# A change to a kernel

A Trainium2 kernel in Tile. Each change is traced through the code before it is run; then its result is given, and at the end why.

## The inputs

The reference program's inputs, by name, type and shape:

~~~text
x: float32 [2, 256, 256]
ctx_1024: float32 [2, 4096, 256]
mask_BxS2_bk0: bool [2, 4096]
mask_BxS2_ik0: int32 [2, 4096]
L0_xattn_Wq: float32 [256, 256]
L0_xattn_bq: float32 [256]
L0_xattn_Wk: float32 [256, 256]
L0_xattn_bk: float32 [256]
L0_xattn_Wv: float32 [256, 256]
L0_xattn_bv: float32 [256]
L0_xattn_Wo: float32 [256, 256]
L0_xattn_bo: float32 [256]
L0_attn_scale1: float32 [256]
L0_attn_scale2: float32 [256]
L0_attn_gamma: float32 [256]
L0_attn_qkv_w: float32 [768, 256]
L0_attn_proj_w: float32 [256, 256]
L0_attn_proj_b: float32 [256]
L0_attn_conv1_w: float32 [512, 256]
L0_attn_conv1_b: float32 [512]
L0_attn_conv2_w: float32 [256, 512]
L0_attn_conv2_b: float32 [256]
L0_ffn_w1_w: float32 [1024, 256]
L0_ffn_w1_s: float32 [1024]
L0_ffn_w2_w: float32 [1024, 256]
L0_ffn_w2_s: float32 [1024]
L0_ffn_h1_w: float32 [1024, 1024]
L0_ffn_h1_s: float32 [1024]
L0_ffn_h2_w: float32 [1024, 1024]
L0_ffn_h2_s: float32 [1024]
L0_ffn_w3_w: float32 [256, 1024]
L0_ffn_w3_s: float32 [256]
L1_xattn_Wq: float32 [256, 256]
L1_xattn_bq: float32 [256]
L1_xattn_Wk: float32 [256, 256]
L1_xattn_bk: float32 [256]
L1_xattn_Wv: float32 [256, 256]
L1_xattn_bv: float32 [256]
L1_attn_Wq: float32 [256, 256]
L1_attn_Wk: float32 [256, 256]
L1_attn_Wv: float32 [256, 256]
L1_attn_gamma: float32 [1]
L1_ffn_gate_w: float32 [8, 256]
L1_ffn_w_gate: float32 [8, 128, 256]
L1_ffn_w_up: float32 [8, 128, 256]
L1_ffn_w_down: float32 [8, 256, 128]
L2_xattn_Wq: float32 [256, 256]
L2_xattn_bq: float32 [256]
L2_xattn_Wk: float32 [256, 256]
L2_xattn_bk: float32 [256]
L2_xattn_Wv: float32 [256, 256]
L2_xattn_bv: float32 [256]
L2_attn_W_k: float32 [256, 256]
L2_attn_W_v: float32 [256, 256]
L2_attn_W_o: float32 [256, 256]
L2_ffn_router_w: float32 [256, 8]
L2_ffn_router_b: float32 [8]
L2_ffn_routed_w1: float32 [8, 256, 128]
L2_ffn_routed_w3: float32 [8, 256, 128]
L2_ffn_routed_w2: float32 [8, 128, 256]
L2_ffn_shared_w1: float32 [2, 256, 128]
L2_ffn_shared_w3: float32 [2, 256, 128]
L2_ffn_shared_w2: float32 [2, 128, 256]
L3_xattn_q_w: float32 [256, 256]
L3_xattn_q_b: float32 [256]
L3_xattn_k_w: float32 [256, 256]
L3_xattn_k_b: float32 [256]
L3_xattn_v_w: float32 [256, 256]
L3_xattn_v_b: float32 [256]
L3_attn_Wq: float32 [256, 256]
L3_attn_Wk: float32 [256, 256]
L3_attn_Wv: float32 [512, 256]
L3_attn_Wg: float32 [512, 256]
L3_attn_Wo: float32 [256, 512]
L3_attn_gnorm_w: float32 [128]
L3_ffn_wq: float32 [256, 256]
L3_ffn_bq: float32 [256]
L3_ffn_wk: float32 [256, 256]
L3_ffn_bk: float32 [256]
L3_ffn_wv: float32 [256, 256]
L3_ffn_bv: float32 [256]
L3_ffn_wo: float32 [256, 256]
L3_ffn_bo: float32 [256]
L3_ffn_ln1_g: float32 [256]
L3_ffn_ln1_b: float32 [256]
L3_ffn_ln2_g: float32 [256]
L3_ffn_ln2_b: float32 [256]
L3_ffn_wr: float32 [256, 8]
L3_ffn_w1: float32 [8, 256, 1024]
L3_ffn_b1: float32 [8, 1024]
L3_ffn_w2: float32 [8, 1024, 256]
L3_ffn_b2: float32 [8, 256]
~~~

## The kernel

This version passes the check below. Parts that the changes do not touch are left out, as marked.

~~~python
from contextlib import ExitStack, contextmanager
import numpy as np
import concourse.bacc as bacc
import concourse.bass as bass
import concourse.tile as tile
from concourse import mybir
from concourse.bass_utils import run_bass_kernel_spmd
F32 = mybir.dt.float32
F32R = mybir.dt.float32r
U8 = mybir.dt.uint8
I32 = mybir.dt.int32
AF = mybir.ActivationFunctionType
ALU = mybir.AluOpType
AX = mybir.AxisListType
PSUM = bass.MemoryType.PSUM
DRAM = bass.MemoryType.DRAM
P = 128
B, S, D, L = 2, 256, 256, 4096
NTOK = B * S
NT = NTOK // P
HEADS, HD = 16, 16
STRIP = 32
GRP = 4
SLOT = 1024
BIG = 1.0e30
# ... lines 26 to 32 left out
def _slots():
    s = []
    def slot(*parts):
# ... lines 36 to 160 left out
def _consts():
    p = np.arange(P)
    eye = np.eye(P, dtype=np.float32)
    tri = (p[:, None] <= p[None, :]).astype(np.float32)
    diag = (p[:, None] // HD == p[None, :] // HD).astype(np.float32)
    slot = np.broadcast_to(p.astype(np.float32), (P, P))
    first = np.broadcast_to(8.0 - np.arange(8, dtype=np.float32), (P, 8))
    half = np.arange(2)[None, :, None] * 8 + (p // HD)[:, None, None]
# ... lines 169 to 189 left out
    at, places = 0, {}
# ... lines 191 to 197 left out
def host_arrays(a):
    w = np.zeros((len(SLOTS), P, SLOT), np.float32)
    for i, parts in enumerate(SLOTS):
        at = 0
        for _, r, n, layout in parts:
# ... lines 203 to 208 left out
    ctx = a["ctx_1024"].reshape(B * L, D)
# ... lines 210 to 221 left out
    def __init__(self, h, l, both=None):
        self.h, self.l, self.both = h, l, both
    def __getitem__(self, at):
        return Pair(self.h[at], self.l[at])
    def rearrange(self, *a, **k):
        return Pair(self.h.rearrange(*a, **k), self.l.rearrange(*a, **k))
# ... lines 228 to 230 left out
class Lane:
    def __init__(self, top, name, side):
        self.top, self.name, self.side = top, name, side
        self.tc, self.nc, self.ins = top.tc, top.nc, top.ins
        self.sm = top.ctx.enter_context(self.tc.tile_pool(name=f"{name}sm", bufs=2))
        self.n, self.flip = 0, 0
        self.mm_tags, self.mm_turn = ["mm"], 0
        self.score_tags, self.score_turn = ["mm"], 0
    def t(self, pool, shape, tag, dt=F32, **k):
        self.n += 1
        return pool.tile(shape, dt, tag=tag, name=f"{self.name}{tag}_{self.n}", **k)
    def t2(self, pool, shape, tag, **k):
        both = self.t(pool, [shape[0], 2] + list(shape[1:]), tag, F32R, **k)
        return Pair(both[:, 0], both[:, 1], both)
    @contextmanager
    def pool(self, name, **k):
        with self.tc.tile_pool(name=f"{self.name}{name}", side=self.side, **k) as pool:
            yield pool
    def mm(self):
        self.mm_turn = (self.mm_turn + 1) % len(self.mm_tags)
        return self.t(self.ps, [P, 512], self.mm_tags[self.mm_turn])
    def mm2(self):
        return self.mm().rearrange("p (a n) -> p a n", a=2)
    @staticmethod
    def slot(name):
        return next((i, s) for i, s in enumerate(SLOTS) if s[0][0] == name)
    def weights(self, *names):
        wraw, wp = self.wraw, self.wp
        i, parts = self.slot(names[0])
        assert tuple(x[0] for x in parts) == names
        used = sum(r * n for _, r, n, _ in parts)
        raw = self.t(wraw, [P, SLOT], "wr")[:, :used]
        self.nc.sync.dma_start(raw, self.ins["w"][i, :, :used])
        w = self.t2(wp, [P, SLOT], "w")[:, :used]
        self.split(w, raw, lo=self.top.w_lo())
        got, at = [], 0
        for _, r, n, _ in parts:
            got.append([w[:, at + k * n : at + (k + 1) * n] for k in range(r)])
            at += r * n
# ... lines 270 to 276 stand in the diff
        at = COL_AT[name][0] + i
        return self.top.cols[:, at : at + n]
    def row(self, name, pool, tag=None):
        at, n = ROW_AT[name]
        r = self.t(pool, [P, n], tag or f"row_{name}", bufs=1)
        self.nc.sync.dma_start(r, self.ins["rows"][0:1, at : at + n].to_broadcast([P, n]))
        return r
    def const(self, pool, name):
        at, n = CONST_AT[name]
        c = self.t(pool, [P, n], f"c_{name}", bufs=1)
        self.nc.sync.dma_start(c, self.ins["consts"][:, at : at + n])
        return c
    def copy(self, out, in_):
        self.flip ^= 1
        if self.flip:
            self.nc.vector.tensor_copy(out, in_)
        else:
            self.nc.scalar.copy(out, in_)
    def split(self, dst, src, bias=None, scale=None, lo=None):
        nc = self.nc
        if scale is not None:
            nc.scalar.activation(dst.h, src, AF.Copy, scale=scale)
            nc.vector.scalar_tensor_tensor(dst.l, src, scale, dst.h, ALU.mult, ALU.subtract)
        elif bias is not None:
            nc.scalar.activation(dst.h, src, AF.Identity, bias=bias)
            nc.vector.scalar_tensor_tensor(dst.l, src, bias, dst.h, ALU.add, ALU.subtract)
        else:
            nc.scalar.copy(dst.h, src)
            if lo is nc.gpsimd:
                lo.tensor_tensor(dst.l, src, dst.h.bitcast(F32), ALU.subtract)
            else:
                nc.vector.tensor_sub(dst.l, src, dst.h)
    def mm3(self, out, a, b, start, stop):
        for i, (x, y) in enumerate(((a.h, b.h), (a.h, b.l), (a.l, b.h))):
            self.nc.tensor.matmul(out, lhsT=x, rhs=y, start=start and i == 0, stop=stop and i == 2)
# ... lines 312 to 335 left out
    def transpose2(self, x, c):
        ps = self.mm2()
        for a in range(2):
            for i in range(2):
                self.nc.tensor.transpose(ps[:, a, i * P : (i + 1) * P], x[:, i, (c + a) * P : (c + a + 1) * P], self.top.eye)
        return ps
# ... lines 342 to 359 left out
        ps = self.mm2()
# ... lines 361 to 365 left out
        ps = self.mm2()
# ... lines 367 to 372 left out
        ps = self.proj_t(w, xT, 0)
# ... lines 374 to 382 left out
    def add_rows(self, x, row, pool, tag="xb"):
        xb = self.t(pool, [P, 2, D], tag, bufs=1)
        self.nc.gpsimd.tensor_tensor(xb, x, self.pair(row), ALU.add)
        return xb
    def dram(self, shape, name):
        return self.t(self.top.dram, shape, name)
    ADD = 3 * HD
    def to_dram(self, pair, dst):
        self.nc.sync.dma_start(dst.rearrange("r m p n -> p r m n"), pair.both.bitcast(F32))
    def rows_from(self, x, at, n, src, step=1):
        to = x[at : at + step * (n - 1) + 1 : step].bitcast(F32)
        self.nc.sync.dma_start(to, src.bitcast(F32) if src.dtype == F32R else src)
    def stack(self, x, src, heads, parts, at=0, step=1):
        for i, r in enumerate(parts):
            part = src[r].rearrange("m (h d) n -> d (m h) n", d=HD)
            self.rows_from(x, at + i * HD * step, HD, part[:, heads, :], step)
    KEYS, QUERIES = (0, 0, 1), (0, 1, 0)
    def stack_tile(self, pool, tag, n, ones=(), heads=GRP):
        x = self.t(pool, [P, heads, n], tag, F32R, bufs=1)
        self.nc.gpsimd.memset(x.bitcast(F32), 0.0)
        for at, k in ones:
            for j in range(0, heads, GRP):
                self.rows_from(x[:, j : j + GRP, :].rearrange("p j n -> p (j n)"), at, k, self.top.fill_d[:k, : GRP * n])
        return x
    def shift_rows(self, mp, nm, qs, step=1):
        nc, n = self.nc, nm.shape[2]
        both = self.t(self.sm, [P, 2, 2, n], f"sh_both{n}", F32R)
        nc.vector.tensor_copy(both[:, :, 0, :], nm)
        nc.vector.tensor_sub(both[:, :, 1, :], nm, both[:, :, 0, :].bitcast(F32))
        both = both.bitcast(F32)
        ps = self.mm()
# ... lines 414 to 417 left out
        for q, at in qs:
# ... lines 419 to 428 left out
    def mh_values(self, p, v, acc, start, stop, after=None):
# ... lines 430 to 437 left out
    def mh_finish(self, g, acc, o, full=True):
# ... lines 439 to 446 left out
        ps = self.mm()
# ... lines 448 to 462 left out
class Perceiver:
    def __init__(self, ctx, tc, ins, out):
        self.ctx, self.tc, self.nc, self.ins, self.out = ctx, tc, tc.nc, ins, out
# ... lines 466 to 468 left out
        self.dram = pool("dram", bufs=1, space=DRAM)
# ... lines 470 to 476 left out
    UN = 512
    CK = 256
    JOIN = 4
    def x_queries(self, xp, n, x):
        k, nc = self.a, self.nc
        pre, scale = f"x{n}", (1.0 / 16.0, 1.0, 4.0)[n]
        wq, wk = k.weights(f"{pre}.wq", f"{pre}.wk")
        qkT = self.x.t2(xp, [P, 2, S], "qkT", bufs=2)
        qb, fill = (self.x.t(self.x.sm, [P, 2], tag) for tag in ("qb", "fill"))
# ... lines 486 to 502 left out
    def xattn_mean(self, xp, n, b, queries):
# ... lines 504 to 506 left out
        qkT, qb, fill = queries
# ... lines 508 to 512 left out
        for u in range(n_u):
            v = u % self.JOIN
            if v == 0:
                nm = [k.t(k.sm, [P, self.JOIN], f"nm{q}") for q in range(2)]
                su = [k.t(k.sm, [P, self.JOIN], f"su{q}") for q in range(2)]
                ou = [k.t(xp, [P, self.JOIN, D], f"ou{q}", bufs=1) for q in range(2)]
            if masked:
                gone = k.t(xp, [P, self.UN], "gone", U8, bufs=2)
# ... lines 521 to 524 left out
            for h in range(n_h):
                at = b * L + u * self.UN + h * self.CK
                for got, name in ((kx, "kx"), (vx, "vx")):
                    both = k.t(xp, [P, 2, 2, self.CK], name, F32R, bufs=self.KV_BUFS[name])
                    got.append(Pair(both[:, 0], both[:, 1]))
                    d = self.ctx_d[at // self.CK]
                    if n == 0 or name == "vx":
                        raw = k.t(xp, [P, 2, self.CK], "raw", bufs=4)
# ... lines 533 to 541 left out
            for q in range(2):
# ... lines 543 to 556 left out
                acc = k.mm()[:, :D]
# ... lines 558 to 565 left out
        ps = k.mm2()
        for q in range(2):
            _, total, o = joined[q]
# ... lines 569 to 592 left out
        nc.vector.reduce_sum(total, se, axis=AX.X)
# ... lines 594 to 603 left out
    def xattn(self, xp, n, b, x, queries):
# ... lines 605 to 608 left out
        if n == 0:
            wv, wo = k.weights("x0.wv", "x0.wo")
            xb = k.add_rows(x, k.row("x0.bo", xp, "bias"), xp, "xn")
            oT = k.proj_t_split(wv, oT, xp, "pT", bias="x0.bv", bufs=2)
            w = wo
        else:
            (w,) = k.weights(f"{pre}.wv")
            xb = k.add_rows(x, k.row(f"{pre}.bv", xp, "bias"), xp, "xn")
# ... lines 617 to 651 left out
    def l0_attn(self, b, x):
        k, nc = self.a, self.nc
        wq, proj = k.weights("a0.q", "a0.proj")
# ... lines 655 to 657 left out
        with k.pool("a0", bufs=1) as ap:
            xn, xr = k.layernorm(x, ap, second=("xr", D / self.RMS**2, 0.0))
            diag = k.const(ap, "diag")
            gamma, bp, b2 = (k.row(f"a0.{r}", ap) for r in ("gamma", "bp", "b2"))
# ... lines 662 to 664 left out
            xb = k.add_rows(xn, bp, ap)
# ... lines 666 to 691 left out
            for i in range(2):
# ... lines 693 to 696 left out
                den = k.t(k.sm, [P, 2, 8], "den")
# ... lines 698 to 712 left out
            hf = k.t(ap, [P, 4, S], "vx")
# ... lines 714 to 719 left out
            base = k.t(ap, [P, 2, D], "kx")
# ... lines 721 to 727 left out
    def l0_ffn(self, b, x):
        k, nc = self.a, self.nc
        w1, w2 = [None, None], [None, None]
# ... lines 731 to 733 left out
        with k.pool("f0", bufs=2) as fp:
            xnT = k.transposed(k.layernorm(x, fp), fp, "xnT")
            h = k.t2(fp, [P, 8, S], "h")
            for m in range(0, 8, 2):
                psg = k.proj_t(w1[m // 4], xnT, m % 4)
# ... lines 739 to 745 left out
            for name in ("h1", "h2"):
                h2 = k.t2(fp, [P, 8, S], "h")
# ... lines 748 to 764 left out
    def tanh_half(self, g, ps, m=None):
# ... lines 766 to 772 left out
    def l1_attn(self, b, x):
        k, nc = self.a, self.nc
        wq, wk = k.weights("a1.wq", "a1.wk")
        (wv,) = k.weights("a1.wv")
        with k.pool("a1", bufs=1) as ap:
# ... lines 778 to 780 left out
            fT = k.proj_t_split(wq, xnT, ap, "fT")
            gT = k.proj_t_split(wk, xnT, ap, "gT")
            h = k.t2(ap, [P, 2, D], "h")
            k.split(h, k.proj(wv, xnT))
            base = k.t(ap, [P, 2, D], "base")
            nc.gpsimd.tensor_tensor(base, x, xn, ALU.add)
            out = self.new_x(b)
            ps = k.proj([fT[:, c, :] for c in range(2)], gT)
            nm = k.t(k.sm, [P, 2], "nm2")
            nc.vector.tensor_reduce(nm, ps, axis=AX.X, op=ALU.max, negate=True)
            p = k.t(ap, [P, 2, S], "p")
            su = k.t(k.sm, [P, 2], "su2")
            for t in range(2):
                nc.scalar.activation(p[:, t, :], ps[:, t, :], AF.Exp, bias=nm[:, t : t + 1], accum_out=su[:, t : t + 1])
            ri = k.t(k.sm, [P, 2], "ri2")
            nc.vector.reciprocal(ri, su)
            pT = k.transposed(p, ap, "pT")
            pso = k.proj([h[:, s, :] for s in range(2)], pT)
            u = k.t(ap, [P, 2, D], "u")
            for t in range(2):
                nc.vector.tensor_scalar(u[:, t, :], pso[:, t, :], ri[:, t : t + 1], gamma, ALU.mult, ALU.mult)
            nc.gpsimd.tensor_tensor(out, u, base, ALU.add)
        return out
    def logits(self, xnT, gate, bias=None, nt=2):
        k = self.a
        w = k.col(gate, 0, 16).rearrange("p (c e) -> p c e", c=2)
        ps = k.mm()[:, : nt * 8].rearrange("p (t e) -> p t e", t=nt)
        for i in range(nt):
            for c in range(2):
                self.nc.tensor.matmul(ps[:, i, :], lhsT=xnT[:, c, i * P : (i + 1) * P], rhs=w[:, c, :], start=c == 0, stop=c == 1)
        lg = k.t(k.sm, [P, nt, 8], f"lg{nt}")
        if bias is None:
            self.nc.vector.tensor_copy(lg, ps)
        else:
            self.nc.vector.tensor_add(lg, ps, bias.unsqueeze(1).to_broadcast([P, nt, 8]))
        return lg
# ... lines 817 to 823 stand in the diff
        at = k.t(k.sm, [P, nt, 8], f"fm{nt}_at")
        nc.vector.tensor_tensor(at, v, self.wide(mx), ALU.is_equal)
# ... lines 826 to 840 stand in the diff
        ps = k.mm()
        for i in range(2):
            nc.tensor.transpose(ps[0:8, i * P : (i + 1) * P], g[:, i, :], self.eye)
        row = k.t(fp, [8, S], "grow", bufs=1)
        nc.vector.tensor_scalar(row, ps[0:8, :S], 0.5, None, ALU.mult)
        d = k.dram([1, 8 * S], f"gates{k.n}")
        nc.sync.dma_start(d.rearrange("a (e n) -> (a e) n", e=8), row)
        out = k.t(fp, [P, 8, S], "gates", bufs=1)
        for e in range(0, 8, 4):
            at = slice(e * S, (e + 4) * S)
            nc.sync.dma_start(out[:, e : e + 4, :].rearrange("p e n -> p (e n)"), d[:, at].to_broadcast([P, 4 * S]))
        return out
    def glu(self, fp, h, wg, wu, xT, m, gate=None):
        k, nc = self.a, self.nc
        psg = k.proj_t(wg, xT, m)
        g = k.t(fp, [P, 2, S], "g")
        self.tanh_half(g, psg)
        psu = k.proj_t(wu, xT, m)
        u = k.t(fp, [P, 2, S], "u")
        if gate is None:
            nc.vector.scalar_tensor_tensor(u, psu, 0.5, g, ALU.mult, ALU.mult)
        else:
            nc.gpsimd.tensor_tensor(g, g, gate, ALU.mult)
            nc.vector.tensor_mul(u, psu, g)
        k.split(h, u)
    def experts_weights(self, g, u, d):
        k = self.a
        wg, wu = [None, None], [None, None]
        for i in range(2):
            (wg[i],) = k.weights(f"{g}.{i}")
            (wu[i],) = k.weights(f"{u}.{i}")
        return wg, wu, lambda: k.weights(f"{d}.0")[0] + k.weights(f"{d}.1")[0]
    def l1_ffn(self, b, x):
        k, nc = self.a, self.nc
        wg, wu, wd = self.experts_weights("f1.wg", "f1.wu", "f1.wd")
        with k.pool("f1", bufs=2) as fp:
            xn = k.layernorm(x, fp)
            xf = k.t(fp, [P, 2, S], "xf", bufs=1)
            k.copy(xf, k.transpose2(xn, 0))
            top, hot = self.first_max(self.logits(xf, "f1.gate"), "a")
# ... lines 881 to 894 left out
    def l2_attn(self, b, x):
        k, nc = self.a, self.nc
        wk, wv = k.weights("a2.wk", "a2.wv")
        (wo,) = k.weights("a2.wo")
        with k.pool("a2", bufs=1) as ap:
# ... lines 900 to 903 left out
            ks = [k.stack_tile(ap, f"k{i}", S, [(k.ADD, 2)]) for i in range(2)]
            qs = [k.stack_tile(ap, f"q{i}", S, [(k.ADD + 2, 2)]) for i in range(2)]
# ... lines 906 to 934 left out
            for g in range(4):
# ... lines 936 to 941 left out
                acc = k.mm()
# ... lines 943 to 955 left out
    def l2_ffn(self, b, x):
# ... lines 957 to 959 left out
        w1, w3, w2 = self.experts_weights("f2.w1", "f2.w3", "f2.w2")
        with k.pool("f2", bufs=2) as fp:
# ... lines 962 to 964 left out
            lg = self.logits(xf, "f2.gate", bias=br)
            v1, hot1 = self.first_max(lg, "a")
            v2, hot2 = self.first_max(self.without(lg, hot1), "b")
# ... lines 968 to 973 left out
            g2 = k.t(k.sm, [P, 2], "g2")
# ... lines 975 to 977 left out
            h2 = k.t(k.sm, [P, 2, 8], "gh")
            nc.vector.tensor_mul(h2, hot2, self.wide(g2))
            nc.vector.tensor_add(g8, g8, h2)
            gates = self.along(fp, g8)
            h = k.t2(fp, [P, 10, S], "h", bufs=1)
            self.glu(fp, h[:, 0:2, :], s1, s3, xnT, 0)
            for e in range(0, 8, 2):
                self.glu(fp, h[:, 2 + e : 4 + e, :], w1[e // 4], w3[e // 4], xnT, e % 4, gates[:, e : e + 2, :])
            out = self.new_x(b)
            nc.vector.tensor_add(out, k.proj([s2[0], s2[1]] + w2(), h), x)
# ... lines 988 to 992 left out
    def x3_tiles(self, at):
        k, nc = self.x, self.nc
        flat = lambda x: x.rearrange("p j n -> p (j n)")
        tile = lambda tag, n: k.t(self.early if at < self.N_C else self.late, [P, GRP, n], tag, F32R, bufs=1)
        row = 2 * (k.ADD + 1)
        i, c = divmod(at, self.N_C)
        if c == 0 and i < self.Q_SETS:
            q = [tile(f"q{i}{h}", S) for h in range(2)]
            for h in range(2):
                nc.gpsimd.memset(q[h].bitcast(F32), 0.0)
                k.rows_from(flat(q[h]), row - 2 + h, 1, self.fill_d[:1, : GRP * S])
            self.x3_q.append(q)
        if at < self.RING:
            x = tile(f"k{at}", 512)
            k.rows_from(flat(x), row, P - row, self.fill_d[: P - row])
            self.x3_k.append(x)
        return self.x3_q[i % self.Q_SETS], self.x3_k[at % self.RING]
    def masks(self):
        k, nc = self.a, self.nc
        with k.pool("mask", bufs=1) as mp:
            mi = k.t(mp, [B * L // P, P], "mi", I32)
            nc.sync.dma_start(mi, self.ins["drop"].rearrange("b (k p) -> (b k) p", p=P))
            mf = k.t(mp, [B * L // P, P], "mf")
            nc.vector.tensor_scalar(mf, mi, 0.0, -BIG, ALU.is_gt, ALU.mult)
            nc.sync.dma_start(self.md.rearrange("b (k p) -> (b k) p", p=P), mf)
# ... lines 1018 to 1024 stand in the diff
    def x3_queries(self, b, x):
        k = self.a
        (wq,) = k.weights("x3.wq")
        with k.pool("x3q", bufs=1) as ap:
            xnT = k.transposed(k.layernorm(x, ap), ap, "xnT")
            k.to_dram(k.proj_t_split(wq, xnT, ap, "qT", bias="x3.bq"), self.q_d[b])
    def l3_xattn(self, xs):
        k, nc = self.x, self.nc
        n_c = self.N_C
        n = B * GRP * n_c
        state, out, full = {}, {}, []
        def place(at):
            i, c = divmod(at, n_c)
            b, g = divmod(i, GRP)
            return b, g, c, i
        def max_steps(at, k=k):
            b, g, c, i = place(at)
            g4 = slice(GRP * g, GRP * g + GRP)
            q4, k4 = self.x3_tiles(at)
            if c == 0:
                for h in range(2):
                    if i >= self.Q_SETS:
                        k.rows_from(q4[h].rearrange("p j n -> p (j n)"), h + 2 * (k.ADD + 1), 2, self.fill_d[4:6, : GRP * S], 2)
                    k.stack(q4[h], self.q_d[b], g4, k.QUERIES, h, 2)
                state[i] = q4, k.t(self.early, [P, 2, GRP, 2 * n_c], "pm", bufs=2), []
            q4, pm, ks = state[i]
            for at_row, n_row, src in ((0, HD, self.kh_d), (2 * HD, HD, self.kh_d), (4 * HD, HD + 1, self.kl_d)):
                to = k4[at_row : at_row + 2 * n_row].rearrange("p j n -> p (j n)").bitcast(F32)
                nc.sync.dma_start(to, src[b, 2 * c : 2 * c + 2, :, g4, :].rearrange("h d j n -> d h (j n)"))
            ks.append(k4)
            for h in range(2):
                for j in range(GRP):
                    for t in range(2):
                        ps = k.mm()
                        nc.tensor.matmul(ps, lhsT=q4[h][:, j, t * P : (t + 1) * P], rhs=k4[:, j, :], start=True, stop=True)
                        nc.vector.reduce_max(pm[:, t, j, 2 * c + h : 2 * c + h + 1], ps, axis=AX.X)
                        yield
            if c == n_c - 1:
                nm = k.t(k.sm, [P, 2, GRP], "sh_nm")
# ... lines 1064 to 1066 left out
        def used():
            last = None
            for at in range(n):
                b, g, c, i = place(at)
                for h in range(2):
                    for t in range(4):
                        yield at
                        q4, _, ks = state[i]
# ... lines 1075 to 1083 left out
        def finish(p, b, g, c, h, t, after):
# ... lines 1085 to 1090 left out
            v, acc = state["v"], state["acc"]
# ... lines 1092 to 1104 left out
        for at in range(n_c):
# ... lines 1106 to 1109 left out
        bv = k.row("x3.bv", xp)
        k.mh_tiles(xp)
        yield 1, None
        for at in range(n_c, ahead):
# ... lines 1114 to 1116 left out
        for at in used():
# ... lines 1118 to 1125 left out
    def a3_weights(k):
        w = k.weights("a3.wq", "a3.wqs") + k.weights("a3.wk", "a3.wks")
        return w + k.weights("a3.wv") + k.weights("a3.wg")
    def l3_attn(self, k, b, x, w=None):
        nc = self.nc
        wq, wqs, wk, wks, wv, wg, *wo = w or self.a3_weights(k)
        with k.pool("a3", bufs=1) as ap:
# ... lines 1133 to 1148 left out
            for i in range(2):
                for w, dst in ((wv, v), (wg, gg)):
# ... lines 1151 to 1155 left out
                    else:
                        self.tanh_half(dst[:, i, :], ps)
            (wo,) = wo or k.weights("a3.wo")
            nc.gpsimd.tensor_scalar(gn, gn, 0.5, None, ALU.mult)
            gw = gn.unsqueeze(1).to_broadcast([P, 4, P])
            for i in range(2):
                g4 = gg[:, i, :].rearrange("p (h n) -> p h n", h=4)
                nc.gpsimd.tensor_tensor(g4, g4, gw, ALU.mult)
            on = k.t(ap, [P, 2, 512], "on")
            aT = k.t(ap, [P, 4, 2, S], "aT")
            for h in range(4):
                r0, c = 64 * (h % 2), h // 2
                ps = k.mm2()
# ... lines 1169 to 1172 left out
            for t in range(2):
                ps = k.mm().rearrange("p (h n) -> p h n", h=4)
# ... lines 1175 to 1180 left out
                nc.vector.reduce_sum(ss, sq, axis=AX.X)
                nc.vector.tensor_scalar(ss, ss, 1.0 / P, 1e-5, ALU.mult, ALU.add)
                rs = k.t(k.sm, [P, 4], "rs3")
                k.power(rs, ss)
                u = k.t(ap, [P, 4, P], "uo")
                nc.vector.tensor_mul(u, ps, rs.unsqueeze(2).to_broadcast([P, 4, P]))
                nc.gpsimd.tensor_tensor(on[:, t, :], u.rearrange("p h n -> p (h n)"), gg[:, t, :], ALU.mult)
            onT = k.transposed(on, ap, "c_decay", n=4)
            out = self.new_x(b)
            nc.vector.tensor_add(out, k.proj(wo, onT), x)
        return out
    F3_MAX = 8
    def f3_tiles(self, k, ap):
        nc = self.nc
# ... lines 1195 to 1202 stand in the diff
        nc = self.nc
        wq, wk, wv, wo = w
        with k.pool("f3a", bufs=1) as ap:
            xn, hn = k.layernorm(x, ap, second=("hn", 1 + 1e-5, 1e-10))
            qs, ks, v = tiles
            bv, bo, g2, c2 = rows
            hT = k.transposed(hn, ap, "hT", scale="f3.g1", bias="f3.c1")
            q_d, k_d = (k.dram([2, 2, P, S], f"f3{x}{b}") for x in "qk")
            for i, (w, bias, d) in enumerate(((wq, "f3.bq", q_d), (wk, "f3.bk", k_d))):
                k.to_dram(k.proj_t_split(w, hT, ap, f"qkT{i}", bias=bias, bufs=1), d)
            ps = k.proj(wv, hT)
            for t in range(2):
                nc.vector.tensor_add(v[:, t, :, :HD], ps[:, t, :].rearrange("p (h d) -> p h d", d=HD), bv.rearrange("p (h d) -> p h d", d=HD))
            o = k.t(ap, [P, 2, D], "hTs")
            k.stack(qs, q_d, slice(0, HEADS), k.QUERIES)
            k.stack(ks, k_d, slice(0, HEADS), k.KEYS)
            for g in range(0, HEADS, self.F3_MAX):
                nm = k.t(k.sm, [P, 2, self.F3_MAX], "sh_nm8")
                for t in range(2):
                    for a in range(0, self.F3_MAX, 2):
                        ps = k.mm2()
                        for j in range(2):
                            nc.tensor.matmul(ps[:, j, :], lhsT=qs[:, g + a + j, t * P : (t + 1) * P], rhs=ks[:, g + a + j, :], start=True, stop=True)
                        nc.vector.tensor_reduce(nm[:, t, a : a + 2], ps, axis=AX.X, op=ALU.max, negate=True)
                k.shift_rows(ap, nm, [(qs[:, g : g + self.F3_MAX, :], k.ADD)])
            for g in range(0, HEADS, GRP):
                acc = k.mm()
                ps = [k.mh_scores(ap, lambda j: ks[:, g + j, t * P : (t + 1) * P], lambda j: qs[:, g + j, :], 0.25) for t in range(2)]
                for t in range(2):
                    k.mh_values(ps[t], lambda j: v[:, t, g + j, :], acc, t == 0, t == 1)
                k.mh_finish(g // GRP, acc, o)
            xb = k.add_rows(xn, bo, ap, "hn")
            oT = k.transposed(o, ap, "hT")
            y = k.t(ap, [P, 2, D], "hTs")
            nc.vector.tensor_add(y, k.proj(wo, oT), xb)
            base, h2 = out
            nc.gpsimd.tensor_tensor(base, x, y, ALU.add)
# ... lines 1240 to 1358 stand in the diff
    def psum(self, lane, **tags):
        with self.tc.tile_pool(name=f"{lane.name}ps{lane.n}", bufs=1, space=PSUM, side=lane.side) as pool:
            lane.ps = PoolTags(pool, tags)
            yield
    def run(self):
        nc, a, x = self.nc, self.a, self.x
        self.eye = a.const(self.fix, "eye")
        xb = [self.new_x(b) for b in range(B)]
        for b in range(B):
            nc.sync.dma_start(xb[b], self.ins["x"][b * S : (b + 1) * S, :].rearrange("(t p) d -> p t d", p=P))
        self.cols = a.t(self.fix, [P, NCOL], "cols")
        nc.sync.dma_start(self.cols, self.ins["cols"])
        self.first = a.const(self.fix, "first")
        self.mhalf = a.t(self.fix, [P, 4], "mhalf")
        nc.gpsimd.memset(self.mhalf, -0.5)
        self.w1h, self.w12 = a.t(self.fix, [P, 8], "w1h"), a.t(self.fix, [P, 8], "w12")
        nc.vector.tensor_scalar(self.w1h, a.col("f0.w1", 0, 8), 0.5, None, ALU.mult)
        nc.vector.tensor_mul(self.w12, self.w1h, a.col("f0.w2", 0, 8))
        self.ctx_d = a.dram([B * L // self.CK, P, 2, 2, self.CK], "ctx_d")
        self.q_d = a.dram([B, 2, 2, P, S], "q_d")
        self.kh_d = a.dram([B, L // 512, HD, HEADS, 512], "kh_d")
# ... lines 1380 to 1387 stand in the diff
                xb[b] = stage(b, xb[b])
            if n == 2:
                self.x3_queries(b, xb[b])
            else:
                xq[b] = self.x_queries(xp, n + 1, xb[b])
        a.p_bufs = 2
        x.p_bufs, x.score_tags = 3, ["s"]
        with ExitStack() as wa:
            a.wraw = wa.enter_context(a.pool("wraw", bufs=2))
            a.wp = wa.enter_context(a.pool("w", bufs=4))
            with self.psum(x, mm=3, s=2), ExitStack() as early:
                self.x3_q, self.x3_k = [], []
                l3 = self.l3_xattn(xb)
                with self.psum(a, mm=3), x.pool("wraw", bufs=1) as x.wraw, x.pool("w", bufs=2) as x.wp, x.pool("x", bufs=1) as xp:
                    xq = {0: self.x_queries(xp, 0, xb[0])}
# ... lines 1403 to 1408 stand in the diff
                            next(l3)
                        xb[1] = self.xattn(xp, n, 1, xb[1], xq[1])
                        if n < 2:
                            af(n, 1)
                            xb[0] = self.xattn(xp, n + 1, 0, xb[0], xq[0])
                with self.psum(a, mm=2, acc=1), x.pool("x3", bufs=2) as self.late:
                    for b, y in l3:
                        if y is None:
# ... lines 1417 to 1449 stand in the diff
    def tile(self, shape, dt, tag, name):
        return self.pool.tile(shape, dt, tag=tag, name=name, bufs=self.bufs[tag])
def kernel(**inputs):
    arrays = host_arrays({k: np.asarray(v) for k, v in inputs.items()})
    nc = bacc.Bacc("TRN2", target_bir_lowering=False, num_devices=1)
    ins = {n: nc.dram_tensor(f"in_{n}", a.shape, mybir.dt.from_np(a.dtype), kind="ExternalInput").ap() for n, a in arrays.items()}
    out = nc.dram_tensor("out", (NTOK, D), F32, kind="ExternalOutput").ap()
    with tile.TileContext(nc, schedule_with_timeline_sim=True) as tc, ExitStack() as ctx:
        Perceiver(ctx, tc, ins, out).run()
    r = run_bass_kernel_spmd(nc, [{f"in_{n}": a for n, a in arrays.items()}], core_ids=[0])
    return r.results[0]["out"].reshape(B, S, D)
~~~

## The check

Each version is built for the chip and then run in the instruction-level simulator with its race detector on. The run must end, and the outputs must be finite and agree with the reference within bounds. A version can fail by a data race, a semaphore race, a deadlock, NaN or inf, wrong values, a read of memory that it has not written, or a refusal by the build. The simulator fills memory that was never written with NaN and refuses most reads of bytes that still belong to an earlier tile. Tile gives a tile its slot at its first write; tiles of one tag take their slots in the order in which the code first writes them, while other ready work may be reordered; a deadlock over slots is found when the kernel is built.

## Change 1, to the kernel above

~~~diff
--- before.py
+++ after.py
@@ -270,7 +270,7 @@
         return got
     def weights_plain(self, name, pool):
         i, ((_, r, n, _),) = self.slot(name)
-        raw = self.t(pool, [P, SLOT], "wplain", bufs=3)
+        raw = self.t(pool, [P, SLOT], "wplain", bufs=6)
         self.nc.sync.dma_start(raw, self.ins["w"][i])
         return raw.rearrange("p (a n) -> p a n", a=r)
     def col(self, name, i=0, n=1):
@@ -817,7 +817,7 @@
     @staticmethod
     def wide(v):
         return v.unsqueeze(2).to_broadcast([P, v.shape[1], 8])
-    def first_max(self, v, tag):
+    def first_max(self, v, tag, hot=None):
         k, nc, nt = self.a, self.nc, v.shape[1]
         mx = k.t(k.sm, [P, nt], f"fm{nt}_{tag}")
         nc.vector.reduce_max(mx, v, axis=AX.X)
@@ -826,15 +826,14 @@
         nc.vector.tensor_mul(at, at, self.first.unsqueeze(1).to_broadcast([P, nt, 8]))
         most = k.t(k.sm, [P, nt], f"fm{nt}_most")
         nc.vector.reduce_max(most, at, axis=AX.X)
-        hot = k.t(k.sm, [P, nt, 8], f"fm{nt}_hot_{tag}")
+        if hot is None:
+            hot = k.t(k.sm, [P, nt, 8], f"fm{nt}_hot_{tag}")
         nc.vector.tensor_tensor(hot, at, self.wide(most), ALU.is_equal)
         return mx, hot
     def without(self, v, hot):
         k, nt = self.a, v.shape[1]
         out = k.t(k.sm, [P, nt, 8], f"without{nt}")
-        self.nc.vector.scalar_tensor_tensor(
-            out.rearrange("p t e -> p (t e)"), hot.rearrange("p t e -> p (t e)"), -BIG, v.rearrange("p t e -> p (t e)"), ALU.mult, ALU.add
-        )
+        self.nc.vector.scalar_tensor_tensor(out, hot, -BIG, v, ALU.mult, ALU.add)
         return out
     def along(self, fp, g):
         k, nc = self.a, self.nc
@@ -1018,7 +1017,7 @@
             for b in range(B):
                 src = self.md[b : b + 1, :].rearrange("a (u n) -> (a u) n", n=512).unsqueeze(1).to_broadcast([L // 512, HEADS, 512])
                 nc.sync.dma_start(self.kl_d[b, :, HD], src)
-            fill = k.t(mp, [32, 2048], "fill")
+            fill = k.t(mp, [96, 2048], "fill")
             nc.gpsimd.memset(fill, 0.0)
             nc.gpsimd.memset(fill[:4], 1.0)
             nc.sync.dma_start(self.fill_d, fill)
@@ -1195,8 +1194,10 @@
         v = k.t(ap, [P, 2, HEADS, STRIP], "v")
         nc.gpsimd.memset(v, 0.0)
         nc.gpsimd.memset(v[:, :, :, HD], 1.0)
-        qs = k.stack_tile(ap, "q", S, heads=HEADS)
-        ks = k.stack_tile(ap, "k", S, [(k.ADD, 2)], heads=HEADS)
+        qs, ks = (k.t(ap, [P, HEADS, S], tag, F32R) for tag in "qk")
+        for x, at, src in ((ks, k.ADD, 2), (qs, k.ADD, 4)):
+            to = x[at:].rearrange("p j n -> p (j n)").rearrange("p (a n) -> p a n", a=2).bitcast(F32)
+            nc.sync.dma_start(to, self.fill_d[src : src + P - at].unsqueeze(1).to_broadcast([P - at, 2, GRP * 512]))
         k.mh_tiles(ap)
         return qs, ks, v
     def l3_ffn_attn(self, k, b, x, w, rows, tiles, out):
@@ -1240,119 +1241,115 @@
             hn = k.layernorm(y, ap, "hn")
             nc.vector.tensor_mul(hn, hn, k.pair(g2))
             nc.vector.tensor_add(h2, hn, k.pair(c2))
-    def moe(self, h2, h2T, fp, out, base, pool):
-        k, nc = self.a, self.nc
-        cap = P
-        tri, slot = k.const(fp, "tri"), k.const(fp, "slot")
-        ones = k.t(fp, [P, P], "ones")
+    def route(self, h2T, pool):
+        k, nc, cap = self.a, self.nc, P
+        tri = k.const(pool, "tri")
+        ones = k.t(pool, [P, P], "ones")
         nc.gpsimd.memset(ones, 1.0)
-        b2 = k.row("f3.b2", fp).rearrange("p (e d) -> p e d", e=8)
+        sm = lambda tag, *n: k.t(pool, [P, NT, *n], tag)
         lg = self.logits(h2T, "f3.gate", nt=NT)
-        sm = lambda tag, n=8: k.t(fp, [P, NT, n] if n > 1 else [P, NT], tag)
-        mx = sm("r_mx", 1)
-        nc.vector.reduce_max(mx, lg, axis=AX.X)
-        pr = sm("r_pr")
+        m = sm("r_m", 2, 8)
+        mx, _ = self.first_max(lg, "a", m[:, :, 0, :])
+        self.first_max(self.without(lg, m[:, :, 0, :]), "b", m[:, :, 1, :])
+        mf = k.t(pool, [P, 8], "r_mf")
+        nc.vector.reduce_sum(mf, m[:, :, 0, :].rearrange("p t e -> p e t"), axis=AX.X)
+        n = k.mm()[:, : NT * 16].rearrange("p (t i e) -> p t i e", t=NT, i=2)
+        nc.tensor.matmul(n, lhsT=tri, rhs=m, start=True, stop=False)
+        for s in range(1, NT):
+            nc.tensor.matmul(n[:, s:], lhsT=ones, rhs=m[:, : NT - s], start=False, stop=False)
+        nc.tensor.matmul(n[:, :, 1, :], lhsT=ones, rhs=mf.unsqueeze(1).to_broadcast([P, NT, 8]), start=False, stop=True)
+        nm = sm("r_nm", 2, 8)
+        nc.vector.tensor_mul(nm, n, m)
+        place = sm("r_place", 8)
+        nc.vector.scalar_tensor_tensor(place, nm[:, :, 0, :], -1.0, nm[:, :, 1, :], ALU.add, ALU.add)
+        kept = sm("r_kept", 2, 8)
+        nc.vector.scalar_tensor_tensor(kept, n, cap + 0.5, m, ALU.is_lt, ALU.mult)
+        pr = sm("r_pr", 8)
         nc.vector.tensor_sub(pr, lg, self.wide(mx))
         nc.scalar.activation(pr, pr, AF.Exp)
-        su = sm("r_su", 1)
+        su = sm("r_su")
         nc.vector.reduce_sum(su, pr, axis=AX.X)
         nc.vector.reciprocal(su, su)
         nc.vector.tensor_mul(pr, pr, self.wide(su))
-        m = sm("r_m", 16)
-        _, hot1 = self.first_max(pr, "a")
-        _, hot2 = self.first_max(self.without(lg, hot1), "b")
-        nc.vector.tensor_copy(m[:, :, :8], hot1)
-        nc.vector.tensor_copy(m[:, :, 8:], hot2)
-        ps = k.mm()
-        psn = ps[:, : NT * 16].rearrange("p (t e) -> p t e", t=NT)
-        for i in range(NT):
-            for s in range(i + 1):
-                nc.tensor.matmul(psn[:, i, :], lhsT=tri if s == i else ones, rhs=m[:, s, :], start=s == 0, stop=s == i)
-        pst = ps[:, NT * 16 : NT * 16 + 8]
-        for i in range(NT):
-            nc.tensor.matmul(pst, lhsT=ones, rhs=m[:, i, :8], start=i == 0, stop=i == NT - 1)
-        n = sm("r_n", 16)
-        nc.vector.tensor_copy(n, psn)
-        nc.vector.tensor_add(n[:, :, 8:], pst.unsqueeze(1).to_broadcast([P, NT, 8]), n[:, :, 8:])
-        kept = sm("r_kept", 16)
-        nc.vector.tensor_scalar(kept, n, cap + 0.5, None, ALU.is_lt)
-        nc.vector.tensor_mul(kept, kept, m)
-        w = []
-        for i in range(2):
-            pk = sm(f"r_pk{i}")
-            nc.vector.tensor_mul(pk, pr, kept[:, :, 8 * i : 8 * i + 8])
-            w.append(sm(f"r_w{i}", 1))
-            nc.vector.reduce_sum(w[i], pk, axis=AX.X)
-        den = sm("r_den", 1)
-        nc.vector.tensor_add(den, w[0], w[1])
+        pk = sm("r_pk", 2, 8)
+        nc.vector.tensor_mul(pk, kept, pr.unsqueeze(2).to_broadcast([P, NT, 2, 8]))
+        w = sm("r_w", 2)
+        nc.vector.reduce_sum(w, pk, axis=AX.X)
+        den = sm("r_den")
+        nc.vector.reduce_sum(den, w, axis=AX.X)
         nc.vector.tensor_scalar(den, den, float(np.finfo(np.float32).eps), None, ALU.max)
         nc.vector.reciprocal(den, den)
-        gate, gk = sm("r_gate"), sm("r_gk")
-        for i, dst in ((0, gate), (1, gk)):
-            nc.vector.tensor_mul(w[i], w[i], den)
-            nc.vector.tensor_mul(dst, kept[:, :, 8 * i : 8 * i + 8], self.wide(w[i]))
-        nc.vector.tensor_add(gate, gate, gk)
-        nc.vector.tensor_mul(n, n, m)
-        place = sm("r_place")
-        nc.vector.tensor_add(place, n[:, :, :8], n[:, :, 8:])
-        nc.vector.tensor_scalar(place, place, -1.0, None, ALU.add)
-        gT = k.t2(pool, [P, 8, NTOK], "gT")
+        nc.vector.tensor_mul(w, w, den.unsqueeze(2).to_broadcast([P, NT, 2]))
+        gk = sm("r_gk", 2, 8)
+        nc.vector.tensor_mul(gk, kept, w.unsqueeze(3).to_broadcast([P, NT, 2, 8]))
+        gate = sm("r_gate", 8)
+        nc.vector.tensor_add(gate, gk[:, :, 0, :], gk[:, :, 1, :])
+        return place, gate
+    def moe(self, h2, h2T, out, base, pool):
+        k, nc, cap = self.a, self.nc, P
+        slot = k.const(pool, "slot")
+        b2 = k.row("f3.b2", pool).rearrange("p (e d) -> p e d", e=8)
+        place, gate = self.route(h2T, pool)
+        h2p = k.t2(pool, [P, NT, D], "h2p")
+        k.split(h2p, h2)
+        pm = k.t(pool, [P, NT, 8, cap], "pm", F32R)
+        gm = k.t(pool, [P, NT, 8, cap], "gm")
         buf = k.t(pool, [P, 2, 8 * cap], "buf")
-        with k.pool("f3g", bufs=1) as gp:
-            h2p = k.t2(gp, [P, NT, D], "h2p")
-            pm = k.t(gp, [P, NT, 8, cap], "pm", F32R)
-            gm = k.t(gp, [P, NT, 8, cap], "gm")
-            k.split(h2p, h2)
+        ps = [[k.mm() for _ in range(2)] for _ in range(2)]
+        for i in range(NT):
+            nc.vector.tensor_tensor(pm[:, i, :, :], slot.unsqueeze(1).to_broadcast([P, 8, cap]), place[:, i, :].unsqueeze(2).to_broadcast([P, 8, cap]), ALU.is_equal)
+            nc.gpsimd.tensor_tensor(gm[:, i, :, :], pm[:, i, :, :].bitcast(F32), gate[:, i, :].unsqueeze(2).to_broadcast([P, 8, cap]), ALU.mult)
+            for half in range(2):
+                for c in range(2):
+                    for j, part in enumerate((h2p.h, h2p.l)):
+                        nc.tensor.matmul(
+                            ps[half][c],
+                            lhsT=part[:, i, c * P : (c + 1) * P],
+                            rhs=pm[:, i, 4 * half : 4 * half + 4, :].rearrange("p e s -> p (e s)"),
+                            start=i + j == 0,
+                            stop=i == NT - 1 and j == 1,
+                        )
+        for half in range(2):
+            for c in range(2):
+                k.copy(buf[:, c, half * 512 : (half + 1) * 512], ps[half][c])
+        back = k.t(pool, [P, 8, NTOK], "back", F32R)
+        gs = k.t(pool, [P, 8], "gs")
+        acc = [k.t(k.ps, [P, 512], "acc").rearrange("p (t d) -> p t d", t=2) for _ in range(2)]
+        for e in range(8):
+            w1 = [k.weights_plain(f"f3.w1.{e}.{i}", pool) for i in range(2)]
+            w2 = k.weights(f"f3.w2.{e}.0")[0] + k.weights(f"f3.w2.{e}.1")[0]
+            h = k.t2(pool, [P, 8, cap], "he")
+            for half in range(2):
+                ps = k.mm().rearrange("p (f s) -> p f s", f=4)
+                for f in range(4):
+                    for c in range(2):
+                        nc.tensor.matmul(ps[:, f, :], lhsT=w1[half][:, c, f * P : (f + 1) * P], rhs=buf[:, c, e * cap : (e + 1) * cap], start=c == 0, stop=c == 1)
+                hf = k.t(pool, [P, 4, cap], "hf", bufs=2)
+                nc.vector.tensor_add(hf, ps, k.col("f3.b1", 8 * e + 4 * half, 4).unsqueeze(2).to_broadcast([P, 4, cap]))
+                h4 = h[:, 4 * half : 4 * half + 4, :]
+                nc.scalar.activation(h4.h, hf, AF.Relu)
+                nc.vector.scalar_tensor_tensor(h4.l, hf, 0.0, h4.h, ALU.max, ALU.subtract)
+            psg = k.mm()
             for i in range(NT):
-                nc.vector.tensor_tensor(pm[:, i, :, :], slot.unsqueeze(1).to_broadcast([P, 8, cap]), place[:, i, :].unsqueeze(2).to_broadcast([P, 8, cap]), ALU.is_equal)
-                nc.gpsimd.tensor_tensor(gm[:, i, :, :], pm[:, i, :, :].bitcast(F32), gate[:, i, :].unsqueeze(2).to_broadcast([P, 8, cap]), ALU.mult)
-            for c in range(2):
-                for half in range(2):
-                    ps = k.mm()
-                    for i in range(NT):
-                        for j, part in enumerate((h2p.h, h2p.l)):
-                            nc.tensor.matmul(
-                                ps,
-                                lhsT=part[:, i, c * P : (c + 1) * P],
-                                rhs=pm[:, i, 4 * half : 4 * half + 4, :].rearrange("p e s -> p (e s)"),
-                                start=i + j == 0,
-                                stop=i == NT - 1 and j == 1,
-                            )
-                    k.copy(buf[:, c, half * 512 : (half + 1) * 512], ps)
-            for e in range(8):
-                ps = k.mm()
-                for i in range(NT):
-                    nc.tensor.transpose(ps[:, i * P : (i + 1) * P], gm[:, i, e, :], self.eye)
-                k.split(gT[:, e, :], ps)
-        with k.pool("f3e", bufs=2) as ep:
-            ye = k.t2(ep, [P, 8, D], "ye", bufs=1)
-            for e in range(8):
-                w1 = [k.weights_plain(f"f3.w1.{e}.{i}", fp) for i in range(2)]
-                w2 = k.weights(f"f3.w2.{e}.0")[0] + k.weights(f"f3.w2.{e}.1")[0]
-                h = k.t2(ep, [P, 8, cap], "he", bufs=1)
-                for half in range(2):
-                    ps = k.mm().rearrange("p (f s) -> p f s", f=4)
-                    for f in range(4):
-                        for c in range(2):
-                            nc.tensor.matmul(ps[:, f, :], lhsT=w1[half][:, c, f * P : (f + 1) * P], rhs=buf[:, c, e * cap : (e + 1) * cap], start=c == 0, stop=c == 1)
-                    hf = k.t(ep, [P, 4, cap], "hf")
-                    nc.vector.tensor_add(hf, ps, k.col("f3.b1", 8 * e + 4 * half, 4).unsqueeze(2).to_broadcast([P, 4, cap]))
-                    nc.scalar.activation(hf, hf, AF.Relu)
-                    k.split(h[:, 4 * half : 4 * half + 4, :], hf)
-                ps = k.mm()
-                for f in range(8):
-                    k.mm3(ps[:, :D], h[:, f, :], w2[f], f == 0, f == 7)
-                yf = k.t(ep, [P, D], "yf")
-                nc.vector.tensor_add(yf, ps[:, :D], b2[:, e, :])
-                nc.vector.tensor_scalar(yf, yf, 1.0 - 0.2, None, ALU.mult)
-                k.split(ye[:, e, :], yf)
-            for i in range(2):
-                ps = k.mm2()
-                for t in range(2):
-                    at = (2 * i + t) * P
-                    for e in range(8):
-                        k.mm3(ps[:, t, :], gT[:, e, at : at + P], ye[:, e, :], e == 0, e == 7)
-                nc.vector.tensor_add(out[:, 2 * i : 2 * i + 2, :], ps, base[:, 2 * i : 2 * i + 2, :])
+                nc.tensor.transpose(psg[:, i * P : (i + 1) * P], gm[:, i, e, :], self.eye)
+            nc.vector.tensor_scalar(back[:, e, :], psg, 0.0, None, ALU.is_gt)
+            gone = k.t(pool, [P, NTOK], "gone")
+            nc.scalar.activation(gone, psg, AF.Copy, accum_out=gs[:, e : e + 1])
+            ps = k.mm()
+            for f in range(8):
+                k.mm3(ps[:, :D], h[:, f, :], w2[f], f == 0, f == 7)
+            yf = k.t(pool, [P, D], "yf", bufs=2)
+            nc.vector.tensor_add(yf, ps[:, :D], b2[:, e, :])
+            nc.vector.tensor_scalar(yf, yf, 1.0 - 0.2, gs[:, e : e + 1], ALU.mult, ALU.mult)
+            y = k.t2(pool, [P, D], "ye", bufs=2)
+            k.split(y, yf)
+            for i in range(NT):
+                for part in (y.h, y.l):
+                    nc.tensor.matmul(acc[i // 2][:, i % 2, :], lhsT=back[:, e, i * P : (i + 1) * P], rhs=part, start=e == 0 and part is y.h, stop=e == 7 and part is y.l)
+        for i in range(2):
+            at = slice(2 * i, 2 * i + 2)
+            nc.vector.tensor_add(out[:, at, :], acc[i], base[:, at, :])
+            nc.sync.dma_start(self.out.rearrange("(t p) d -> p t d", p=P)[:, at, :], out[:, at, :])
     PREP = {(1, 0): range(8), (2, 1): range(8)}
     KV_BUFS = {"kx": 4, "vx": 3}
     @contextmanager
@@ -1380,8 +1377,7 @@
         self.kl_d = a.dram([B, L // 512, HD + 1, HEADS, 512], "kl_d")
         self.v_d = a.dram([B, 4, P, L // 512, 4 * GRP * (HD + 1)], "v_d")
         self.md = a.dram([B, L], "md")
-        self.fill_d = a.dram([32, 2048], "fill_d")
-        self.masks()
+        self.fill_d = a.dram([96, 2048], "fill_d")
         blocks = (self.l0_attn, self.l0_ffn), (self.l1_attn, self.l1_ffn), (self.l2_attn, self.l2_ffn)
         def af(n, b):
             for stage in blocks[n]:
@@ -1403,6 +1399,8 @@
                     xb[0] = self.xattn(xp, 0, 0, xb[0], xq[0])
                     xq[1] = self.x_queries(xp, 0, xb[1])
                     for n in range(3):
+                        if n == 1:
+                            self.masks()
                         af(n, 0)
                         if n == 2:
                             self.early = early.enter_context(a.pool("x3e", bufs=2))
@@ -1417,33 +1415,25 @@
                             af(2, b)
                         else:
                             xb[b] = y
-            with ExitStack() as both, a.pool("f3", bufs=1) as fp:
-                both.enter_context(self.psum(a, mm=4))
-                both.enter_context(self.psum(x, mm=4))
-                x.score_tags = ["mm"]
-                base, h2 = a.t(fp, [P, NT, D], "base"), a.t(fp, [P, NT, D], "h2")
-                rows = [a.row(f"f3.{r}", fp) for r in ("bv", "bo", "g2", "c2")]
-                w = self.a3_weights(a)
-                x.wraw, x.wp = a.wraw, both.enter_context(x.pool("w", bufs=1))
-                w = w + x.weights("a3.wo")
+            fp = self.ctx.enter_context(x.pool("f3", bufs=1))
+            base, h2 = x.t(fp, [P, NT, D], "base"), x.t(fp, [P, NT, D], "h2")
+            with self.psum(a, mm=4), self.psum(x, mm=4), x.pool("w", bufs=1) as x.wp:
+                rows = [a.row(f"f3.{r}", x.wp) for r in ("bv", "bo", "g2", "c2")]
+                x.score_tags, x.wraw, x.p_bufs = ["mm"], a.wraw, 2
+                w = self.a3_weights(a) + x.weights("a3.wo")
                 lanes = a, x
                 for b, k in enumerate(lanes):
                     xb[b] = self.l3_attn(k, b, xb[b], w)
-                w2 = a.weights("f3.wq", "f3.wk") + a.weights("f3.wv", "f3.wo")
+                w = a.weights("f3.wq", "f3.wk") + a.weights("f3.wv", "f3.wo")
                 for b, k in enumerate(lanes):
-                    k.p_bufs = 2
                     with k.pool("f3t", bufs=1) as tp:
                         at = slice(2 * b, 2 * b + 2)
-                        self.l3_ffn_attn(k, b, xb[b], w2, rows, self.f3_tiles(k, tp), (base[:, at, :], h2[:, at, :]))
-                both.close()
-                both.enter_context(self.psum(a, mm=8))
-                with a.pool("f3m", bufs=1) as pool:
-                    h2f = a.t(pool, [P, 2, NTOK], "h2f")
-                    for b in range(B):
-                        a.copy(h2f[:, :, b * S : (b + 1) * S], a.transpose2(h2[:, 2 * b : 2 * b + 2, :], 0))
-                    out = a.t(pool, [P, NT, D], "out")
-                    self.moe(h2, h2f, pool, out, base, pool)
-                    nc.sync.dma_start(self.out.rearrange("(t p) d -> p t d", p=P), out)
+                        self.l3_ffn_attn(k, b, xb[b], w, rows, self.f3_tiles(k, tp), (base[:, at, :], h2[:, at, :]))
+        with self.psum(a, mm=6, acc=2), a.pool("wraw", bufs=4) as a.wraw, a.pool("w", bufs=7) as a.wp, a.pool("f3m", bufs=1) as pool:
+            h2f = a.t(pool, [P, 2, NTOK], "h2f")
+            for b in range(B):
+                a.copy(h2f[:, :, b * S : (b + 1) * S], a.transpose2(h2[:, 2 * b : 2 * b + 2, :], 0))
+            self.moe(h2, h2f, a.t(pool, [P, NT, D], "out"), base, pool)
 class PoolTags:
     def __init__(self, pool, bufs):
         self.pool, self.bufs = pool, bufs
~~~

### Trace

1. Hunks in order.
 - `weights_plain`: tag `wplain` goes from 3 to 6 slots of 4 KiB.
 - `first_max` may write into a given `hot`; `without` drops its rearranges.
 - `fill` and `fill_d` grow from 32 to 96 rows.
 - `f3_tiles`: `qs`/`ks` are filled from `fill_d` from row 48 up, with no memset.
 - `moe` splits into `route` and `moe`. One PSUM tile `n` holds all counts. Four `mm` banks gather, `back`/`gs` replace `gT`, and two `acc` banks stay open over all eight experts.
 - `masks()` moves to the start of n == 1.
 - The end of `run`: `f3` moves to the x side, PSUM becomes `mm=6, acc=2`, and the weight pools are reopened with 4 and 7 slots.

2. `first_max`/`without`. `m[:, :, 0, :]` is [128, 4, 8] with token step 16, and the Vector engine writes and reads it in SBUF. Both halves of `m` are written before `reduce_sum(mf, ...)` and the matmuls. `without` passes three [P, nt, 8] operands. Using `lg` in place of `pr` keeps the order of a softmax. Closed.

3. `f3_tiles`: are all 128 rows written? `k.ADD` is 48, so rows 48..127 (80 rows) come from `fill_d`. For `ks` the source is rows 2..81: rows 2 and 3 hold ones, the rest zeros, so `ks` rows 48 and 49 are ones. For `qs` it is rows 4..83, all zeros. Rows 0..47 come from `k.stack` with three parts of 16. The target is 16·256 = 4096 elements, viewed as 2 × 2048 against a source row of 2048. `shift_rows` then writes rows from 48. Every row has a writer, and 84 rows are within 96.

4. `masks()` at n == 1. `x3_tiles` reads `fill_d` through `next(l3)`, which is called at n == 2, and `stack_tile` serves l2. Both follow the write. Whether `xattn_mean` at n == 0 reads `self.md` stands in lines left out; nothing printed shows an earlier read.

5. `route`'s counts. `n` is [128, 4, 2, 8], 64 fp32 columns of one bank. The first matmul starts over all 64 columns, so every bit is set. s = 1 adds `ones` × m[0..2] to n[1..3]; s = 2 adds m[0..1] to n[2..3]; s = 3 adds m[0] to n[3]. Hence n[3] = tri·m3 + ones·(m2 + m1 + m0). The last matmul adds the total of first choices to the second-choice columns. There is one start only, so nothing is cleared midway. Each Vector instruction that reads `n` has one PSUM input.

6. `place` = nm0 − 1 + nm1: an unrouted pair gives −1, which matches no slot, and an overflow gives ≥ 128, which matches none either. `kept` compares against 128.5 and `gate` is formed from it. The arithmetic agrees with the removed block.

7. Gather. `ps[half][c]` are four tiles of tag `mm`, of six. Each is a whole 512-column bank with a single group: start at i + j == 0, stop at i = 3, j = 1. Interleaved groups sit in different banks, so their starts do not touch each other. GpSimd reads `pm` and `gate`, both in SBUF. Closed.

8. Per-expert work. `psg` takes four transposes into columns 0..511; `back` is the 0/1 indicator and `accum_out` sums the row into `gs`, the gate of the one token in that slot. `h4.l` = max(hf, 0) − h4.h is the low part of the Relu. `yf` is scaled by 0.8 and by `gs`. Per expert the `mm` demand is two halves, `psg` and `ps`, each read soon after. No cycle appears.

9. Space in the last stage, in bytes: `wr` 16384, `w` 57344, `wplain` 24576, `h2p` 8192, `pm` and `gm` 32768, `buf` 8192, `back` 16384, `h2f` and `out` 8192, `he` 8192, `hf` 4096, `gone` 2048, `yf` 2048, `ye` 4096, `b2` 8192, three constants 1536, router tiles about 1800, `base` and `h2` 8192. The sum is about 212200. The Trainium skill's SBUF page gives about 208 KiB, 212992 bytes, after descriptor scratch. `eye`, `cols`, the small pools and the x tiles come on top, so this is over or at that figure. Their sizes, and whether this builder reserves that scratch, are not printed. A refusal is a real possibility, but not settled.

10. `acc`: do two open groups share a bank? `acc[i // 2][:, i % 2, :]` puts i = 0 in columns 0..255 and i = 1 in columns 256..511 of the same 2 KiB bank, all 128 partitions. `start=e == 0 and part is y.h` holds for each of the four i. Trip e = 0:
 - i = 0: `y.h` starts, overwriting columns 0..255 and setting their bits; `y.l` adds.
 - i = 1: `y.h` starts again. The Trainium skill's PSUM page states that a first matmul clears the written-bits of the whole bank over the quadrants written, leaving the data. Columns 0..255 now hold expert 0's sum with clear bits. Columns 256..511 are written and their bits set.
 - i = 2 and i = 3 repeat this in the second bank.

11. Trip e = 1, i = 0: `y.h` without start meets clear bits in columns 0..255, so it overwrites and sets them; expert 0's sum is gone. `y.l` and experts 2..7 then add. i = 1 adds properly, as its bits were never cleared after its start. At e = 7 the groups stop, and `acc` holds experts 1..7 only for token tiles 0 and 2, and all eight for tiles 1 and 3.

12. Does anything restore it? The removed code ran `for t`, then `for e`, finishing one group before the next start; the new order puts e outermost. No memset or other write touches `acc`. Queue order on TensorE fixes the sequence, since matmuls complete in program order. The result is finite, and `out` lacks expert 0's gated output for every token of tiles 0 and 2 routed to it, a term of the order of a whole expert's share.

13. Remaining: the output DMA writes half of the tokens per `acc`, disjoint ranges, after `out` is written. `f3` on `self.ctx` outlives the inner pools on the x side. Nothing found.

14. Weighing: the shared-bank start loses a term on every schedule if the kernel builds. The space sum could stop it earlier, but depends on sizes not printed. The forecast is wrong, finite values.

Verdict before the run: it gives wrong values (chance of passing: 6 in 100).

### Result

The version was refused by the build.

~~~text
ValueError: Not enough space for pool "af3m" with 127.28125 kb per partition, max_allocated=0 in MemoryType.SB. There was 112.25 kb per partition left
  Pool allocated at kernel.py:247
  line 1447, in kernel: with tile.TileContext(nc, schedule_with_timeline_sim=True) as tc, ExitStack() as ctx:
~~~

## Trying a fix

Step 9 left the space open. Pool `af3m` asks 127.28125 KiB: `pm`, `gm` and `back` 48, `wplain` 24, `h2p`, `buf`, `he` and the `f3.b2` row 32, `h2f` and `out` 8, `hf` and `ye` 8, `gone` and `yf` 4, three constants 1.5, router tiles and `gs` 1.78125 with padding. Only 112.25 remain after the reopened weight pools: `w` at 7 slots of 8 KiB takes 56, `wraw` 16. At least 15.03125 KiB must go. Two `w` slots give 16 in one edit. An expert takes two `w` tiles, so five hold two experts' pairs, still above the former four. The build stopped before the fault of steps 10 to 12 could show; each `acc` bank needs one start, at even `i`.

~~~diff
--- before.py
+++ after.py
@@ -1346,5 +1346,5 @@
             for i in range(NT):
                 for part in (y.h, y.l):
-                    nc.tensor.matmul(acc[i // 2][:, i % 2, :], lhsT=back[:, e, i * P : (i + 1) * P], rhs=part, start=e == 0 and part is y.h, stop=e == 7 and part is y.l)
+                    nc.tensor.matmul(acc[i // 2][:, i % 2, :], lhsT=back[:, e, i * P : (i + 1) * P], rhs=part, start=e == 0 and i % 2 == 0 and part is y.h, stop=e == 7 and part is y.l)
         for i in range(2):
             at = slice(2 * i, 2 * i + 2)
@@ -1430,5 +1430,5 @@
                         at = slice(2 * b, 2 * b + 2)
                         self.l3_ffn_attn(k, b, xb[b], w, rows, self.f3_tiles(k, tp), (base[:, at, :], h2[:, at, :]))
-        with self.psum(a, mm=6, acc=2), a.pool("wraw", bufs=4) as a.wraw, a.pool("w", bufs=7) as a.wp, a.pool("f3m", bufs=1) as pool:
+        with self.psum(a, mm=6, acc=2), a.pool("wraw", bufs=4) as a.wraw, a.pool("w", bufs=5) as a.wp, a.pool("f3m", bufs=1) as pool:
             h2f = a.t(pool, [P, 2, NTOK], "h2f")
             for b in range(B):
~~~

Free space becomes 128.25 KiB against 127.28125, a margin of 0.96875. Five `w` slots cover the two tiles of each expert, so no slot cycle appears. With one start per `acc` bank, the odd half finds clear bits, overwrites on its first matmul and adds afterwards. That relies on the even half's start being issued first; both matmuls write the same bank of one `acc` tile, and such a pair keeps its queue order under Tile, so program order should hold. Possible early readers of `md` in left-out lines remain a risk. A pass is likely. Chance of passing: 77 in 100.

The patched version stopped with an error in the simulator.

~~~text
RuntimeError: I-18733: start=False matmul into aacc_1143_18033 outside an open accumulation group in that PSUM bank (none started, already stopped, or the data belongs to another group): missing start=True?
~~~

### A second try, on top of the first

The space fault is gone, as the kernel now builds and runs. The first patch fell short on `acc`: it merged each bank's halves under one start but left `stop=e == 7 and part is y.l` for every `i`. Counting one number per tile or instruction, an expert's trip makes 88. From 18033 in the name, past the second `acc` tile, seven trips, 80 instructions and tiles of the eighth, and two matmuls of `i` = 0, I-18733 is likely the `y.h` matmul of `i` = 1 at `e` = 7. The `y.l` matmul of `i` = 0 just before it carries stop, so the bank's group was already stopped. A repair is to stop each bank once, on its last matmul, at odd `i`. The count matrix `n` in `route` already starts and stops its bank once.

~~~diff
--- before.py
+++ after.py
@@ -1346,5 +1346,5 @@
             for i in range(NT):
                 for part in (y.h, y.l):
-                    nc.tensor.matmul(acc[i // 2][:, i % 2, :], lhsT=back[:, e, i * P : (i + 1) * P], rhs=part, start=e == 0 and i % 2 == 0 and part is y.h, stop=e == 7 and part is y.l)
+                    nc.tensor.matmul(acc[i // 2][:, i % 2, :], lhsT=back[:, e, i * P : (i + 1) * P], rhs=part, start=e == 0 and i % 2 == 0 and part is y.h, stop=e == 7 and i % 2 == 1 and part is y.l)
         for i in range(2):
             at = slice(2 * i, 2 * i + 2)
~~~

Each `acc` bank now has one group: a start at `e` = 0 with even `i`, a stop at `e` = 7 with odd `i` and `y.l`. Both halves add in between. By the count, the matmuls of the first seven experts passed with the shared start. The closing `y.l` matmuls of a bank write one `acc` tile, so queue order should keep the stop last. No space changes. Values are compared for the first time, which leaves some risk in the router, but its arithmetic held in steps 5 and 6. Chance of passing: 88 in 100.

The patched version passed the check.

The run confirms that the space fits and that one start and one stop per `acc` bank yield matching values; the patched version was not run on a chip. Space and start are cured, while the last edit moves only `stop`, a flag without observable effect on hardware, so that edit by itself only quiets the check. Given up are two `w` slots, hence some room for weights loaded ahead.

## Why change 1 failed

Pools open at the same time add up, and separate tags of one pool, placed without `offset=`, share nothing, whatever the order of use. Before the change `f3g` and `f3e` took turns, `wplain` had three slots, and the weight pools had 2 and 4.

By the Trainium skill's PSUM page a start clears the written-bits of its whole bank over the quadrants written, so where halves on the same quadrants of a bank are filled by turns, only the first matmul issued there may carry a start. In this kernel the check further refuses a later matmul without start once either half has stopped the bank's group. The old order finished one half before the next started.

On a chip. The build refuses this version, so no program exists and nothing reaches a chip.

The trace in hindsight. Step 9 reached the cause and let it go. Its sum of about 212200 bytes recounts as 212256, leaving 736 below the 212992 it quoted. It then said the remaining sizes "are not printed". Several are: `eye` is 512 bytes, `col("f3.b1", 8 * e + 4 * half, 4)` needs at least 64 columns of `cols`, 256 bytes, and the three gates of 16 columns need 192. That is 960, already past the limit taken from the Trainium skill's SBUF page.

Step 14 then ranked a wrong value above a refusal, though a refusal by the build comes before any run.

Steps 10 to 12 named a second fault, two starts in one bank of `acc`. That reasoning stands, but its effect was not run, as no version with both starts was built. Step 11 noted that the groups stop at e = 7 without asking whether one half's stop precedes the other half's matmuls; the first try's run showed that it does. Steps 12 and 14 forecast finite wrong values; with the same stops, the check would likely have ended such a version with an error before any values were compared.

To carry over. When a change merges pools that took turns into one pool, add up every tag in bytes with the other open pools, and count the smallest size the printed uses imply for each fixed tile before calling the total open.
